# A change to a kernel

A Trainium2 kernel in Tile for eight cores. Each change is traced through the code before it is run; then its result is given, and at the end why.

## The inputs

From the reference program:

~~~python
kernel_name = 'mk_adj_preln_d4_adj_r2_753952'
~~~

The reference program's inputs, by name, type and shape, before any split over the cores:

~~~text
x: bfloat16 [1354, 256]
adj: bfloat16 [1354, 1354]
L0_gnn_Wq: bfloat16 [256, 256]
L0_gnn_bq: bfloat16 [256]
L0_gnn_Wk: bfloat16 [256, 256]
L0_gnn_bk: bfloat16 [256]
L0_gnn_Wv: bfloat16 [256, 256]
L0_gnn_bv: bfloat16 [256]
L1_gnn_W_sa: bfloat16 [256, 256]
L1_gnn_a_sa: bfloat16 [1, 512]
L1_gnn_W_gcnb: bfloat16 [256, 256]
L1_gnn_b_gcnb: bfloat16 [256]
L1_gnn_Wa: bfloat16 [1, 512]
L1_gnn_ba: bfloat16 [1]
L1_gnn_Wb: bfloat16 [1, 512]
L1_gnn_bb: bfloat16 [1]
L2_gnn_W: bfloat16 [256, 256]
L2_gnn_b: bfloat16 [256]
L3_gnn_W: bfloat16 [256, 256]
L3_gnn_U: bfloat16 [256, 256]
~~~

## The kernel

This version passes the check below. Parts that the changes do not touch are left out, as marked.

~~~python
import numpy as np
import ml_dtypes
import concourse.bass as bass
from concourse import mybir
BF = mybir.dt.bfloat16
F32 = mybir.dt.float32
AF = mybir.ActivationFunctionType
OP = mybir.AluOpType
AX = mybir.AxisListType
N, D, NC = 1354, 256, 8
Q = 170
NT = (96, 74)
WT = (96, 80)
NCH = (6, 5)
C0 = (0, 6)
C = 11
BIG = 1.0e30
VW = 258
BANKS = ((0, 3), (3, 3), (6, 3), (9, 2))
TBANKS = (((0, 5), (5, 5), (10, 1)), ((0, 6), (6, 5)))
ALL = [list(range(NC))]
def input_shard_spec():
    return {}
# ... lines 24 to 37 left out
def kernel(tc, ins, outs):
    with tc.manual_schedule():
        _body(tc, ins, outs)
def _body(tc, ins, outs):
# ... lines 42 to 50 left out
    def within(v, lo, hi):
        return nc.s_assert_within(v, lo, hi, skip_runtime_bounds_check_because=why)
# ... lines 53 to 55 left out
    with tc.sbuf_pool(name="sb", bufs=1) as sb, tc.psum_pool(name="ps", bufs=1) as ps:
        def S(shape, dt, name):
            return sb.tile(shape, dt, name=name)
        def bank(name, dt=F32):
            return ps.tile([128, 512 if dt == F32 else 1024], dt, name=name, tag="st", bufs=5)
        def small(name, dt=F32):
            return ps.tile([128, 512 if dt == F32 else 1024], dt, name=name, tag="sm", bufs=3)
# ... lines 63 to 66 left out
        W = {}
        def wtile(nm):
            W[nm] = S([128, 2, D], BF, nm + "_s")
        def loadw(nm, eng):
            if nm not in W:
                wtile(nm)
            eng.dma_start(out=W[nm][:], in_=ins[nm][:, :].rearrange("(k p) f -> p k f", p=128))
        def loadr(nm, n, eng):
            W[nm] = S([1, n], BF, nm + "_s")
            src = ins[nm]
            src = src[:].unsqueeze(0) if len(src.shape) == 1 else src[:, :]
            eng.dma_start(out=W[nm][:], in_=src)
# ... lines 79 to 84 left out
        warm_act = S([1, 2], F32, "warm_act")
        act.activation(warm_act[:, 0:1], warm_src[0:1, 0:1], AF.Exp)
        def warm(n, cols=512):
            w = small("warm")
            for _ in range(n):
                pe.matmul(w[:, 0:cols], warm_src[:, 0:128], warm_src[:, 0:cols], start=True, stop=True)
        loadw("L0_gnn_Wv", act)
        ident = S([128, 128], BF, "ident")
        onesb = S([128, 176], BF, "onesb")
        mhalf = S([128, 2], F32, "mhalf")
        pool.memset(onesb[:], 1.0)
        pool.affine_select(ident[:], onesb[:, 0:128], pattern=[[-1, 128]], compare_op=OP.is_equal,
                           fill=0.0, base=0, channel_multiplier=1)
        pool.memset(mhalf[:], -0.5)
        onesf = S([1, 1], F32, "onesf")
        pool.memset(onesf[:], 1.0)
        ident2 = S([128, 128], BF, "ident2")
        dve.tensor_scalar(ident2[:], ident[:], 2.0, None, OP.mult)
        adjn = S([96, 2, NC * Q], BF, "adjn")
        pool.memset(adjn[:, :, N:NC * Q], 0.0)
        adj = ins["adj"]
        sp.dma_start(out=adjn[0:96, 0, 0:N], in_=adj[bass.ds(row0, 96), :])
# ... lines 107 to 116 left out
        pid16 = S([128, 1], F32, "pid16")
        sp.dma_start(out=pid16[:], in_=pid_d[bass.ds(sp.snap(pid * 128), 128), :])
        hn = [S([96, 2, D], BF, f"hn{i}") for i in range(4)]
        yn = S([96, 2, D], BF, "yn")
        ht = {i: S([128, 2, 176], BF, f"ht{i}") for i in (0, 1, 3)}
        gh = [[S([128, NCH[t], VW if i in (0, 3) else D], BF, f"gh{i}{t}") for t in range(2)] for i in range(4)]
        vn = {i: S([96, 2, D], BF, f"vn{i}") for i in (0, 3)}
        gt0 = [S([128, 2, NC, WT[t]], BF, f"gta{t}") for t in range(2)]
        gt3 = [S([128, 2, NC, WT[t]], BF, f"gtd{t}") for t in range(2)]
        go = [S([NT[t], NC, D], BF, f"go{t}") for t in range(2)]
        vn1 = S([96, 2, VW], BF, "vn1")
        gv1 = [S([128, NCH[t], VW], BF, f"gv1{t}") for t in range(2)]
        srn = S([96, 2], F32, "srn")
        gsr = [S([128, NCH[t], 1], F32, f"gsr{t}") for t in range(2)]
        er = S([96, 2], F32, "er")
        dr = S([96, 2], F32, "dr")
        adjb = [S([96, 2, NC, WT[t]], BF, f"adjb{t}") for t in range(2)]
        pool.memset(ht[0][:, :, Q:176], 0.0)
        for t in range(2):
            pool.memset(adjb[1][:, t, :, 74:80], 0.0)
        pool.memset(hn[0][64:96, 1, :], 0.0)
        pool.memset(vn[0][64:96, 1, :], 0.0)
        for t in range(2):
            pool.memset(gh[0][t][:, :, D:VW], 1.0)
        warm(6)
        shared = [g[:, :, 0:D] for gg in gh for g in gg] + [g[:] for g in gt0 + gt3 + go] + [g[:] for g in gv1 + gsr]
        with tc.collective(replica_groups=ALL, sems=16, shared_outs=shared) as cc:
            sem = list(cc.sems)
            nsem = [0]
            def send(dst, src, pattern, acquire, **sizes):
                s = sem[nsem[0]]
                nsem[0] += 1
                kw = {"sizes": sizes} if sizes else {}
                inc = cc.remote_dma_broadcast_einops(dst, src, remote_sem=s, repeat=pattern, **kw)
                return (s, inc, acquire)
            def send_all(calls):
                s = sem[nsem[0]]
                total, acquires = 0, []
                for f in calls:
                    i0 = nsem[0]
                    _, inc, acq = f()
                    nsem[0] = i0
                    total += inc
                    acquires += acq
                nsem[0] += 1
                return [(s, total, acquires)]
            def arrive(*tokens):
                for s, inc, acquire in tokens:
                    cc.wait_inc(s, inc, acquire=acquire)
            def send_rows(g, h, t):
                w = WT[t]
                return send(g[t][:, :, 0:D], h[0:w, t, :], "R (a c) f -> S (R a) c f", [g[t][:, :, 0:D]], a=16, c=NCH[t])
            def send_t(g, h, t):
                return send(g[t][:], h[:, :, t * 96:t * 96 + WT[t]], "R p k f -> S p k R f", [g[t][:]])
            def key_t(g, k, c):
                t = 0 if c < 6 else 1
                return g[t][:, k].rearrange("p r f -> p (r f)")[:, c - C0[t]::NCH[t]]
            def key_n(g, c):
                t = 0 if c < 6 else 1
                return g[t][:, c - C0[t]]
            ln = {}
            def layernorm(i, src, pre, post, mid=None):
                st, mv, ve, rs, xc = [], [], [], [], []
                ln[i] = (xc, rs)
                for t in range(2):
                    st.append(S([96, 6], F32, f"st{i}{t}"))
                    mv.append(S([96, 2], F32, f"mv{i}{t}"))
                    ve.append(S([96, 1], F32, f"ve{i}{t}"))
                    rs.append(S([96, 1], F32, f"rs{i}{t}"))
                    xc.append(S([96, D], F32, f"xc{i}{t}"))
                def stats(t):
                    dve.bn_stats(st[t][0:NT[t]], src[0:NT[t], t, :])
                def rstd(t):
                    n = NT[t]
                    dve.bn_aggr(mv[t][0:n], st[t][0:n])
                    dve.tensor_scalar(ve[t][0:n], mv[t][0:n, 1:2], 1e-5, None, OP.add)
                    pool.tensor_tensor(rs[t][0:n], ve[t][0:n], mhalf[0:n, 0:1], OP.pow)
                def center(t):
                    n = NT[t]
                    dve.tensor_scalar(xc[t][0:n], src[0:n, t, :], mv[t][0:n, 0:1], 0.0, OP.subtract, OP.max)
                pre(0)
                stats(0)
                rstd(0)
                center(0)
                pre(1)
                stats(1)
                act.mul(hn[i][0:96, 0, :], xc[0][:], rs[0][:])
                send0 = post(0)
                rstd(1)
                if send0:
                    send0()
                center(1)
                if mid:
                    mid()
                dve.tensor_scalar(hn[i][0:74, 1, :], xc[1][0:74], rs[1][0:74], None, OP.mult)
                send1 = post(1)
                if send1:
                    send1()
            def transpose_own(i, t, eng):
                n = NT[t]
                pt = small(f"pt{i}{t}", BF)
                v = pt[:, 0:192].rearrange("p (k f) -> p k f", k=2)
                for k in range(2):
                    pe.transpose(v[:, k, 0:n], hn[i][0:n, t, k * 128:k * 128 + 128], ident[0:n, 0:n])
                dst = ht[i][:, :, t * 96:t * 96 + n]
                if eng is act:
                    act.copy(dst, v[:, :, 0:n])
                else:
                    dve.tensor_copy(dst, v[:, :, 0:n])
            def col_of(row_ap, n, p, off):
                for j in range(n):
                    pe.matmul(p[:, off + j:off + j + 1], row_ap[:, j * 128:(j + 1) * 128], onesb[0:1, 0:1],
                              start=True, stop=True, skip_group_check=True)
            def transpose_w(w, dst, tag, late=False):
                p = small(tag, BF)
                v = p[:, 0:512].rearrange("p (k f) -> p k f", k=2)
                for dk in range(2):
                    for ek in range(2):
                        pe.transpose(v[:, dk, ek * 128:ek * 128 + 128], w[:, ek, dk * 128:dk * 128 + 128], ident[:])
                if late:
                    return lambda: act.copy(dst[:], v)
                act.copy(dst[:], v)
            def matw(lw, rw, dst, scale, tag):
                p = bank(tag)
                v = p[:].rearrange("p (k f) -> p k f", k=2)
                for dk in range(2):
                    for ek in range(2):
                        pe.matmul(v[:, dk, :], lw[:, ek, dk * 128:dk * 128 + 128], rw[:, ek, :],
                                  start=(dk == 0 and ek == 0), stop=(dk == 1 and ek == 1), skip_group_check=True)
                act.mul(dst[:], v, scale)
            def queries(m, hT, t, tag, eng, bias=None):
                n = NT[t]
                p = small(f"{tag}p{t}")
# ... lines 250 to 264 left out
            def values(i, w, t, p):
                n = NT[t]
                for k in range(2):
                    pe.matmul(p[0:n, t * D:t * D + D], ht[i][:, k, t * 96:t * 96 + n], w[:, k, :],
                              start=(t == 0 and k == 0), stop=(k == 1), skip_group_check=True)
            def values_out(i, t, p, eng):
                n = NT[t]
                (act.copy if eng is act else dve.tensor_copy)(vn[i][0:n, t, :], p[0:n, t * D:t * D + D])
# ... lines 273 to 279 left out
            def adj_blocks(t):
                n = NT[t]
                v = adjn[0:n, t, :].rearrange("p (r f) -> p r f", r=NC)
                dve.tensor_copy(adjb[0][0:n, t], v[:, :, 0:96])
                dve.tensor_copy(adjb[1][0:n, t, :, 0:74], v[:, :, 96:Q])
            adjp = [bank(f"adjp{b}", BF) for b in range(4)]
            def adj_tr(b, t):
                c_, nch = BANKS[b]
                n = NT[t]
                for j in range(nch):
                    kt = 0 if c_ + j < 6 else 1
                    src = adjb[kt][0:n, t].rearrange("p r f -> p (r f)")[:, c_ + j - C0[kt]::NCH[kt]]
                    pe.transpose(adjp[b][:, j * Q + t * 96:j * Q + t * 96 + n], src, ident[0:n, 0:n])
            def adj_evac(b, eng):
                c_, nch = BANKS[b]
                d = adjt[:, c_:c_ + nch, :]
                s = adjp[b][:, 0:nch * Q].rearrange("p (c f) -> p c f", f=Q)
                (act.copy if eng is act else dve.tensor_copy)(d, s)
# ... lines 298 to 311 left out
            def mid0():
                adj_blocks(0)
                adj_tr(0, 0)
                adj_tr(1, 0)
                warm(1, 256)
            wv_out = transpose_w(W["L0_gnn_Wv"], wvT, "wvp", True)
            warm(2)
            layernorm(0, xt, lambda t: None, post0, mid0)
            adj_blocks(1)
            act.mul(c0[:], c0p[:, 0:2], 1.0 / 16.0)
# ... lines 322 to 328 left out
            adj_evac(2, dve)
            g0.append(queries(m0, ht[0], 1, "g0", act, c0))
            vp0 = small("vp0")
            for t in range(2):
                values(0, wvT, t, vp0)
            adj_evac(3, act)
            for t in range(2):
                values_out(0, t, vp0, act)
            e_h0 = send_all([lambda t=t: send_rows(gh[0], vn[0], t) for t in range(2)])
            late = ("L1_gnn_W_gcnb", "L3_gnn_W", "L3_gnn_U")
            for nm in late:
                wtile(nm)
                pool.memset(W[nm][:, 0, 0:1], 0.0)
            adjc = S([128, 11, 176], BF, "adjc")
            pool.memset(adjc[:, :, 0:6], 0.0)
            pool.memset(adjc[:, :, 170:176], 1.0)
            pool.memset(adjc[:, 10, :], 0.0)
            diagt = S([128, C, Q], BF, "diagt")
            pool.memset(diagt[:, 0, 0:1], 0.0)
            pool.memset(wcol[:, :, 0:1], 0.0)
            for j, nm in enumerate(("L1_gnn_a_sa", "L1_gnn_Wa", "L1_gnn_Wb")):
                sp.dma_start(out=wcol[:, j, :], in_=ins[nm][:, :].rearrange("o (j p) -> p (o j)", p=128))
            for nm in late:
                loadw(nm, sp)
            loadr("L1_gnn_b_gcnb", D, sp)
            loadr("L2_gnn_b", D, sp)
            sp.dma_start(out=diagt[:], in_=diag_d[:, :, :])
            o7 = sp.snap((pid // 7) * 6)
            dst0 = within(sp.snap(6 - o7), 0, 6)
            colv = adj[:, bass.ds(within(sp.snap(row0 - o7), 0, 1184), Q)]
            sp.dma_start(out=adjc[:, 0:10, bass.ds(dst0, Q)],
                         in_=colv[0:1280, :].rearrange("(c p) i -> p c i", p=128))
            sp.dma_start(out=adjc[0:74, 10, bass.ds(dst0, Q)], in_=colv[1280:1354, :])
            for h in (hn[1], hn[2], vn[3]):
                pool.memset(h[64:96, 1, :], 0.0)
            pool.memset(yn[64:96, 1, :], 0.0)
            pool.memset(ht[3][:, :, Q:176], 0.0)
            pool.memset(vn1[64:96, 1, :], 0.0)
            pool.memset(vn1[:, :, D + 1:VW], 0.0)
            pool.memset(srn[:], 0.0)
            def view(tile, t, nch):
                return tile[:, 0:nch * NT[t]].rearrange("p (c f) -> p c f", f=NT[t])
            def open_bank(tag, t, b, lhs, rhs, pads=False):
                c_, nch = TBANKS[t][b]
                n = NT[t]
                st = bank(f"{tag}{t}{b}")
                v = view(st, t, nch)
                pads = pads and c_ + nch > 6
                if pads:
                    pe.matmul(v, ident[:], padc[:, c_:c_ + nch].unsqueeze(2).to_broadcast([128, nch, n]),
                              start=True, stop=False, skip_group_check=True)
                pe.matmul(v, lhs[:], rhs[:, c_:c_ + nch, t * 96:t * 96 + n], start=not pads, stop=False, skip_group_check=True)
                return v
            def softmax(i, s, g, gt):
                pm = [S([128, 2, NT[t]], BF, f"pm{i}{t}") for t in range(2)]
                nm = [S([NT[t], 1], BF, f"nm{i}{t}") for t in range(2)]
                et = [S([128, C, NT[t]], BF, f"et{i}{t}") for t in range(2)]
                def dots(t, b, j0=0, j1=9):
                    c_, nch = TBANKS[t][b]
                    for j in range(j0, min(j1, nch)):
                        for k in range(2):
                            pe.matmul(s[t][b][:, j, :], key_t(gt, k, c_ + j), g[t][:, k, :],
                                      start=False, stop=(j == nch - 1 and k == 1), skip_group_check=True)
                def top(t, b):
                    dve.tensor_reduce(pm[t][:, b, :], s[t][b].rearrange("p c f -> p f c"), AX.X, OP.max)
                def fold():
                    dve.tensor_tensor(pm[0][:, 0, :], s[0][2][:, 0, :], pm[0][:, 0, :], OP.max)
                def flip(t):
                    p = small(f"mt{i}{t}", BF)
                    for b in range(2):
                        pe.transpose(p[0:NT[t], b * 128:b * 128 + 128], pm[t][:, b, :], ident[:])
                    return p
                def neg(t, p):
                    dve.tensor_reduce(nm[t][:], p[0:NT[t], 0:256], AX.X, OP.max, negate=True)
                def sub(t):
                    n = NT[t]
                    for b, (c_, nch) in enumerate(TBANKS[t]):
                        pe.matmul(s[t][b], nm[t][:].to_broadcast([n, 128]),
                                  ident[0:n, 0:n].unsqueeze(1).to_broadcast([n, nch, n]),
                                  start=False, stop=True, skip_group_check=True)
                def exp(t):
                    for b, (c_, nch) in enumerate(TBANKS[t]):
                        act.activation(et[t][:, c_:c_ + nch, :], s[t][b], AF.Exp)
                return et, dots, top, fold, flip, neg, sub, exp
            def rowsum(tag, et, t):
                p = small(tag)
                for c in range(C):
                    pe.matmul(p[0:NT[t], 0:1], et[:, c, :], onesb[:, 0:1], start=(c == 0), stop=(c == C - 1), skip_group_check=True)
                return p
            def gather(p, g, w, chunks, n, q0=0):
                v = p[:, 0:2 * n].rearrange("p (k f) -> p k f", k=2)
                for c in chunks:
                    for k in range(2):
                        pe.matmul(v[:, k, :], key_n(g, c)[:, k * 128:k * 128 + 128], w[:, c, q0:q0 + n],
                                  start=(c == 0 and k == 0), stop=(c == C - 1), skip_group_check=True)
                return v
            def evac(v, n, name, eng):
                u = S([128, 2, n], BF, name)
                (act.copy if eng is act else dve.tensor_copy)(u[:], v)
                return u
            def attend(p, et, g, t, width, chunks=range(C)):
                n = NT[t]
                for c in chunks:
                    pe.matmul(p[0:n, 0:width], et[t][:, c, :], key_n(g, c)[:, 0:width],
                              start=(c == 0), stop=(c == C - 1), skip_group_check=True)
            def attend_t(tag, p, et, g, den, eng):
                n = NT[1]
                v = gather(small(f"{tag}p"), g, et[1], range(C), n)
                dp = rowsum(f"{tag}d", den[1], 1)
                u = evac(v, n, tag, eng)
                for k in range(2):
                    pe.matmul(p[0:n, k * 128:k * 128 + 128], u[:, k, :], ident[:], start=(k == 0), stop=(k == 1), skip_group_check=True)
                return dp[0:n, 0:1]
            def project(p, u, w, t, start=True):
                n = NT[t]
                for k in range(2):
                    pe.matmul(p[0:n, 0:D], u[:, k, :], w[:, k, :], start=(start and k == 0), stop=(k == 1), skip_group_check=True)
            def open0(t, b):
                s0[t][b] = open_bank("s0", t, b, ident2, adjt, True)
# ... lines 448 to 502 left out
            for m in range(2):
                for k in range(2):
                    pe.matmul(wp[:, D + m:D + m + 1], wsT[:, k, m * 128:m * 128 + 128], wcol[:, 0, k:k + 1],
                              start=(k == 0), stop=(k == 1), skip_group_check=True)
            den0[1] = attend_t("u01", o0[1], et0, gh[0], et0, act)
            act.mul(whl[:, 0, :], wp[:, D:D + 2], 0.99)
            act.mul(wrb[:], wp[0:96, 0:D], -0.99)
# ... lines 510 to 512 left out
            def pre1(t):
                n = NT[t]
                dve.reciprocal(rd0[0:n, t:t + 1], den0[t])
                if t == 1:
                    dot_r(0)
                dve.scalar_tensor_tensor(x1[0:n, t, :], o0[t][0:n, 0:D], rd0[0:n, t:t + 1], xb[0:n, t, :], OP.mult, OP.add)
                if t == 1:
                    dve.scalar_tensor_tensor(whl[:, 1, :], wp[:, D:D + 2], 0.99, whl[:, 0, :], OP.mult, OP.subtract)
            def key_score(t):
                n = NT[t]
                dve.tensor_tensor(srn[0:n, t:t + 1], dr[0:n, t:t + 1], ln[1][1][t][0:n], OP.mult)
            def scaled_values(t):
                n = NT[t]
                act.activation(er[0:96, t:t + 1], srn[0:96, t:t + 1], AF.Exp, scale=1.0 / 99.0)
                p = small(f"vp1{t}")
                for k in range(2):
                    pe.matmul(p[0:n, 0:D], ht[1][:, k, t * 96:t * 96 + n], W["L1_gnn_W_sa"][:, k, :], start=(k == 0), stop=(k == 1))
                act.mul(vn1[0:n, t, 0:D], p[0:n, 0:D], er[0:n, t:t + 1])
            def post1(t):
                if t == 0:
                    key_score(0)
                    act.copy(cnt[0:1, 0, 0:Q], cnt_p[0:1, 0:Q])
                    e_h1.append(send_rows(gh[1], hn[1], t))
                    transpose_own(1, t, act)
                    slope(t)
                    scaled_values(t)
            slb = bank("slb")
            def slope(t):
                n = NT[t]
                for hl in range(2):
                    for k in range(2):
                        pe.matmul(slb[:, t * 96:t * 96 + n], whl[:, hl, k:k + 1].to_broadcast([128, 128]), ht[1][:, k, t * 96:t * 96 + n],
                                  start=(hl == 0 and k == 0), stop=(hl == 1 and k == 1), skip_group_check=True)
            dot_s = S([96, D], F32, "dot_s")
            def dot_r(t):
                n = NT[t]
                dve.scalar_tensor_tensor(dot_s[0:n, :], ln[1][0][t][0:n], 1.0, wrb[0:n, :], OP.mult, OP.mult, accum_out=dr[0:n, t:t + 1])
            cnt_p = small("cntp")
            for c in range(C):
                pe.matmul(cnt_p[0:1, 0:Q], onesb[:, 0:1], at[:, c, :], start=(c == 0), stop=(c == C - 1), skip_group_check=True)
            cnt = S([1, 2, 176], F32, "cnt")
            pool.memset(cnt[:], 1.0)
            b2f = S([1, D], F32, "b2f")
            pool.tensor_copy(b2f[:], W["L2_gnn_b"][:])
            pb = [bank("pb0"), small("pb1")]
            for t in range(2):
                n = NT[t]
                pe.matmul(pb[t][0:n, 0:D], onesb[0:1, 0:n], W["L1_gnn_b_gcnb"][:, :], start=True, stop=False, skip_group_check=True)
            warm(1)
            e_s = []
            def mid1():
                dot_r(1)
                key_score(1)
                e_s.extend(send_all([lambda t=t: send(gsr[t][:], srn[0:WT[t], t:t + 1], "R (a c) f -> S (R a) c f", [gsr[t][:]], a=16, c=NCH[t])
                                     for t in range(2)]))
            layernorm(1, x1, pre1, post1, mid1)
            e_h1.append(send_rows(gh[1], hn[1], 1))
            tt_p = bank("ttp")
            arrive(e_h1[0])
            gather(tt_p, gh[1], adjt, range(0, 1), Q)
            transpose_own(1, 1, act)
            gather(tt_p, gh[1], adjt, range(1, 3), Q)
            slope(1)
            scaled_values(1)
            pool.tensor_copy(vn1[:, :, D], er[:])
            e_v1 = [send(gv1[t][:], vn1[0:WT[t], t, :], "R (a c) f -> S (R a) c f", [gv1[t][:]], a=16, c=NCH[t]) for t in range(2)]
            x1h = S([96, 2, D], F32, "x1h")
            for t in range(2):
                n = NT[t]
                pool.tensor_scalar(x1h[0:n, t, :], x1[0:n, t, :], 0.5, None, OP.add)
            gather(tt_p, gh[1], adjt, range(3, 6), Q)
            arrive(e_h1[1])
            ttv = gather(tt_p, gh[1], adjt, range(6, C), Q)
            wk = S([128, C, Q], F32, "wk")
            et1 = S([128, C, Q], BF, "et1")
            gth = S([96, 4], F32, "gth")
            el = S([96, 2], F32, "el")
            def span(x, t, b):
                c_, nch = TBANKS[t][b]
                return x[t][:, c_:c_ + nch, :]
            arrive(*e_s)
            pa = [bank("pa0"), bank("pa1")]
            def attend1(t, chunks):
                n = NT[t]
                for c in chunks:
                    pe.matmul(pa[t][0:n, 0:D + 1], et1[:, c, t * 96:t * 96 + n], key_n(gv1, c)[:, 0:D + 1],
                              start=(c == 0), stop=(c == C - 1), skip_group_check=True)
            def branch_b(t):
                n = NT[t]
                for k in range(2):
                    pe.matmul(pb[t][0:n, 0:D], tt[:, k, t * 96:t * 96 + n], W["L1_gnn_W_gcnb"][:, k, :],
                              start=False, stop=(k == 1), skip_group_check=True)
            def scores1(b):
                c_, nch = BANKS[b]
                for c in range(c_, c_ + nch):
                    kt = 0 if c < 6 else 1
                    dve.scalar_tensor_tensor(wk[:, c, :], slb[:, 0:Q], gsr[kt][:, c - C0[kt], :], m1[:, c, :], OP.subtract, OP.max)
            def exp1(b):
                c_, nch = BANKS[b]
                act.activation(et1[:, c_:c_ + nch, :], wk[:, c_:c_ + nch, :], AF.Exp, scale=-1.0)
            for b in range(4):
                scores1(b)
            ac = S([128, 11, 176], BF, "ac")
            dve.tensor_scalar(ac[:], adjc[:], 0.0, None, OP.not_equal)
            s3 = S([128, C, Q], BF, "s3")
            def s3_bank(b):
                c_, nch = BANKS[b]
                dve.scalar_tensor_tensor(s3[:, c_:c_ + nch, :], diagt[:, c_:c_ + nch, :], pid16[:, 0:1],
                                         adjt[:, c_:c_ + nch, :], OP.is_equal, OP.add)
            s3_bank(0)
            exp1(0)
            tt = evac(ttv, Q, "tts", act)
            exp1(1)
            gate_p = small("gatep")
            for t in range(2):
                n = NT[t]
                for k in range(2):
                    pe.matmul(gate_p[0:n, t * 4 + 2:t * 4 + 3], ht[1][:, k, t * 96:t * 96 + n], whl[:, 0, k:k + 1],
                              start=(t == 0 and k == 0), stop=(k == 1), skip_group_check=True)
                pe.matmul(gate_p[0:n, t * 4:t * 4 + 2], onesb[0:1, 0:n], gb_r[:], start=False, stop=False, skip_group_check=True)
                for k in range(2):
                    pe.matmul(gate_p[0:n, t * 4:t * 4 + 2], ht[1][:, k, t * 96:t * 96 + n], wg[:, 2 + k, :],
                              start=False, stop=False, skip_group_check=True)
            for t in range(2):
                n = NT[t]
                for k in range(2):
                    pe.matmul(gate_p[0:n, t * 4:t * 4 + 2], tt[:, k, t * 96:t * 96 + n], wg[:, k, :],
                              start=False, stop=(k == 1), skip_group_check=True)
            arrive(e_v1[0])
            attend1(0, range(0, 6))
            branch_b(0)
            branch_b(1)
            attend1(1, range(0, 6))
            exp1(2)
            exp1(3)
            for t in range(2):
                n = NT[t]
                dve.tensor_scalar(gth[0:n, 2 * t:2 * t + 1], gate_p[0:n, 4 * t:4 * t + 1], -60.0, None, OP.max)
                act.activation(gth[0:n, 2 * t + 1:2 * t + 2], gate_p[0:n, 4 * t + 1:4 * t + 2], AF.Tanh, scale=0.5)
                act.activation(el[0:n, t:t + 1], gate_p[0:n, 4 * t + 2:4 * t + 3], AF.Exp, scale=1.0 / 99.0)
            for t in range(2):
                n = NT[t]
                act.activation(gth[0:n, 2 * t:2 * t + 1], gth[0:n, 2 * t:2 * t + 1], AF.Exp, scale=-1.0)
            for t in range(2):
                n = NT[t]
                dve.tensor_scalar(gth[0:n, 2 * t + 1:2 * t + 2], gth[0:n, 2 * t + 1:2 * t + 2], 0.5, 0.5, OP.mult, OP.add)
            for t in range(2):
                n = NT[t]
                dve.tensor_scalar(el[0:n, t:t + 1], el[0:n, t:t + 1], 1e-5, None, OP.mult)
                dve.tensor_scalar(gth[0:n, 2 * t:2 * t + 1], gth[0:n, 2 * t:2 * t + 1], 1.0, None, OP.add)
            yb = S([96, 2, D], F32, "yb")
            y1 = S([96, 2, D], F32, "y1")
            th = [S([96, D], F32, f"th{t}") for t in range(2)]
            x2 = S([96, 2, D], F32, "x2")
            ca = S([96, 2], F32, "ca")
            def y_b(t):
                n = NT[t]
                dve.tensor_scalar(yb[0:n, t, :], pb[t][0:n, 0:D], gth[0:n, 2 * t + 1:2 * t + 2], None, OP.mult)
            def scale_a(t, pa):
                n = NT[t]
                dve.tensor_scalar(ca[0:n, t:t + 1], pa[0:n, D:D + 1], el[0:n, t:t + 1], gth[0:n, 2 * t:2 * t + 1], OP.add, OP.mult)
                dve.reciprocal(ca[0:n, t:t + 1], ca[0:n, t:t + 1])
            def y_a(t, pa):
                n = NT[t]
                dve.scalar_tensor_tensor(y1[0:n, t, :], pa[0:n, 0:D], ca[0:n, t:t + 1], yb[0:n, t, :], OP.mult, OP.add)
                act.activation(th[t][0:n, :], y1[0:n, t, :], AF.Tanh, scale=0.5)
            arrive(e_v1[1])
            attend1(0, range(6, C))
            attend1(1, range(6, C))
            for t in range(2):
                y_b(t)
            for t in range(2):
                scale_a(t, pa[t])
                y_a(t, pa[t])
            def pre2(t):
                n = NT[t]
                dve.scalar_tensor_tensor(x2[0:n, t, :], th[t][0:n, :], 0.5, x1h[0:n, t, :], OP.mult, OP.add)
            def post2(t):
                e_h2.append(send_rows(gh[2], hn[2], t))
            deg_p = bank("degp")
            for c in range(11):
                pe.matmul(deg_p[0:1, 0:Q], onesb[:, 0:1], ac[:, c, 6:176], start=(c == 0), stop=(c == 10), skip_group_check=True)
            act.copy(cnt[0:1, 1, 0:Q], deg_p[0:1, 0:Q])
            w3T = S([128, 2, D], BF, "w3T")
            transpose_w(W["L3_gnn_W"], w3T, "w3p")
            warm(2)
            deg4 = small("deg4")
            for t in range(2):
                n = NT[t]
                pe.matmul(deg4[0:n, t:t + 1], cnt[0:1, 1, t * 96:t * 96 + n], onesf[:], start=True, stop=True, skip_group_check=True)
            warm(2)
            layernorm(2, x2, pre2, post2)
            rdeg = S([96, 2], F32, "rdeg")
            for t in range(2):
                dve.reciprocal(rdeg[0:NT[t], t:t + 1], deg4[0:NT[t], t:t + 1])
            for b in range(1, 4):
                s3_bank(b)
            nb3 = S([128, C, Q], BF, "nb3")
            dve.tensor_scalar(nb3[:], s3[:], 0.0, -BIG, OP.is_le, OP.mult)
            t1T = S([128, 2, D], BF, "t1T")
            matw(W["L3_gnn_U"], w3T, t1T, 1.0, "t1p")
            o2 = [bank("o20"), bank("o21")]
            for t in range(2):
                pe.matmul(o2[t][0:NT[t], 0:D], cnt[0:1, 0, t * 96:t * 96 + NT[t]], b2f[:], start=True, stop=False, skip_group_check=True)
            m3 = S([128, 2, D], BF, "m3")
            matw(t1T, w3T, m3, 1.0, "m3p")
            u2p = [small("u2p0"), small("u2p1")]
            arrive(e_h2[0])
            for t in range(2):
                gather(u2p[t], gh[2], at, range(0, 6), NT[t], t * 96)
            arrive(e_h2[1])
            u2v = [gather(u2p[t], gh[2], at, range(6, C), NT[t], t * 96) for t in range(2)]
            u2 = [evac(u2v[0], 96, "u20", act), evac(u2v[1], 74, "u21", dve)]
            for t in range(2):
                project(o2[t], u2[t], W["L2_gnn_W"], t, False)
            x3 = S([96, 2, D], F32, "x3")
            def pre3(t):
                n = NT[t]
                dve.scalar_tensor_tensor(x3[0:n, t, :], o2[t][0:n, 0:D], rdeg[0:n, t:t + 1], x2[0:n, t, :], OP.mult, OP.add)
            g3 = []
            def post3(t):
                transpose_own(3, t, act)
                if t == 0:
                    s3b[1].append(open_bank("s3", 1, 1, ident, nb3))
                    warm(1, 256)
                else:
                    warm(2, 256)
                g3.append(queries(m3, ht[3], t, "g3", act if t == 0 else dve))
                if t == 0:
                    warm(1)
                return lambda: e_t3.append(send_t(gt3, ht[3], t))
            s3b = [[open_bank("s3", 0, b, ident, nb3) for b in range(3)], [open_bank("s3", 1, 0, ident, nb3)]]
            warm(5)
            layernorm(3, x3, pre3, post3)
            vp3 = small("vp3")
            for t in range(2):
                values(3, W["L3_gnn_W"], t, vp3)
            for t in range(2):
                values_out(3, t, vp3, act)
            e_h3 = send_all([lambda t=t: send_rows(gh[3], vn[3], t) for t in range(2)])
            et3, dots, top, fold, flip, neg, sub, exp = softmax(3, s3b, g3, gt3)
            arrive(e_t3[0])
            dots(0, 0)
            top(0, 0)
            dots(1, 0)
            top(1, 0)
            arrive(e_t3[1])
            dots(0, 2)
            fold()
# ... lines 762 to 776 left out
            for t in range(2):
                for b, (c_, nch) in enumerate(TBANKS[t]):
                    dve.tensor_tensor(span(es3, t, b), span(et3, t, b), s3[:, c_:c_ + nch, t * 96:t * 96 + NT[t]], OP.mult)
            arrive(*e_h3)
# ... lines 781 to 799 left out
~~~

## The check

Each version is built for the chip and then run in the instruction-level simulator with its race detector on. The run must end, and the outputs must be finite and agree with the reference within bounds. A version can fail by a data race, a semaphore race, a deadlock, NaN or inf, wrong values, a read of memory that it has not written, or a refusal by the build. The simulator fills memory that was never written with NaN and refuses most reads of bytes that still belong to an earlier tile. Tile gives a tile its slot at its first write; tiles of one tag take their slots in the order in which the code first writes them, while other ready work may be reordered; a deadlock over slots is found when the kernel is built.

## Change 1, to the kernel above

~~~diff
--- before.py
+++ after.py
@@ -129,6 +129,8 @@
         srn = S([96, 2], F32, "srn")
         gsr = [S([128, NCH[t], 1], F32, f"gsr{t}") for t in range(2)]
         er = S([96, 2], F32, "er")
+        rs2 = S([96, 2], F32, "rs2")
+        gr2 = [S([128, NCH[t], 1], F32, f"gr2{t}") for t in range(2)]
         dr = S([96, 2], F32, "dr")
         adjb = [S([96, 2, NC, WT[t]], BF, f"adjb{t}") for t in range(2)]
         pool.memset(ht[0][:, :, Q:176], 0.0)
@@ -139,7 +141,7 @@
         for t in range(2):
             pool.memset(gh[0][t][:, :, D:VW], 1.0)
         warm(6)
-        shared = [g[:, :, 0:D] for gg in gh for g in gg] + [g[:] for g in gt0 + gt3 + go] + [g[:] for g in gv1 + gsr]
+        shared = [g[:, :, 0:D] for gg in gh for g in gg] + [g[:] for g in gt0 + gt3 + go] + [g[:] for g in gv1 + gsr + gr2]
         with tc.collective(replica_groups=ALL, sems=16, shared_outs=shared) as cc:
             sem = list(cc.sems)
             nsem = [0]
@@ -366,6 +368,7 @@
             pool.memset(vn1[64:96, 1, :], 0.0)
             pool.memset(vn1[:, :, D + 1:VW], 0.0)
             pool.memset(srn[:], 0.0)
+            pool.memset(rs2[:], 0.0)
             def view(tile, t, nch):
                 return tile[:, 0:nch * NT[t]].rearrange("p (c f) -> p c f", f=NT[t])
             def open_bank(tag, t, b, lhs, rhs, pads=False):
@@ -554,10 +557,11 @@
             pool.memset(cnt[:], 1.0)
             b2f = S([1, D], F32, "b2f")
             pool.tensor_copy(b2f[:], W["L2_gnn_b"][:])
-            pb = [bank("pb0"), small("pb1")]
-            for t in range(2):
-                n = NT[t]
-                pe.matmul(pb[t][0:n, 0:D], onesb[0:1, 0:n], W["L1_gnn_b_gcnb"][:, :], start=True, stop=False, skip_group_check=True)
+            pbb = bank("pb")
+            pb = [pbb[:, 0:D], pbb[:, D:2 * D]]
+            for t in range(2):
+                n = NT[t]
+                pe.matmul(pb[t][0:n, :], onesb[0:1, 0:n], W["L1_gnn_b_gcnb"][:, :], start=(t == 0), stop=False, skip_group_check=True)
             warm(1)
             e_s = []
             def mid1():
@@ -570,7 +574,7 @@
             tt_p = bank("ttp")
             arrive(e_h1[0])
             gather(tt_p, gh[1], adjt, range(0, 1), Q)
-            transpose_own(1, 1, act)
+            transpose_own(1, 1, dve)
             gather(tt_p, gh[1], adjt, range(1, 3), Q)
             slope(1)
             scaled_values(1)
@@ -585,8 +589,6 @@
             ttv = gather(tt_p, gh[1], adjt, range(6, C), Q)
             wk = S([128, C, Q], F32, "wk")
             et1 = S([128, C, Q], BF, "et1")
-            gth = S([96, 4], F32, "gth")
-            el = S([96, 2], F32, "el")
             def span(x, t, b):
                 c_, nch = TBANKS[t][b]
                 return x[t][:, c_:c_ + nch, :]
@@ -600,95 +602,131 @@
             def branch_b(t):
                 n = NT[t]
                 for k in range(2):
-                    pe.matmul(pb[t][0:n, 0:D], tt[:, k, t * 96:t * 96 + n], W["L1_gnn_W_gcnb"][:, k, :],
+                    pe.matmul(pb[t][0:n, :], tt[:, k, t * 96:t * 96 + n], W["L1_gnn_W_gcnb"][:, k, :],
                               start=False, stop=(k == 1), skip_group_check=True)
             def scores1(b):
                 c_, nch = BANKS[b]
                 for c in range(c_, c_ + nch):
                     kt = 0 if c < 6 else 1
                     dve.scalar_tensor_tensor(wk[:, c, :], slb[:, 0:Q], gsr[kt][:, c - C0[kt], :], m1[:, c, :], OP.subtract, OP.max)
-            def exp1(b):
-                c_, nch = BANKS[b]
-                act.activation(et1[:, c_:c_ + nch, :], wk[:, c_:c_ + nch, :], AF.Exp, scale=-1.0)
-            for b in range(4):
-                scores1(b)
-            ac = S([128, 11, 176], BF, "ac")
-            dve.tensor_scalar(ac[:], adjc[:], 0.0, None, OP.not_equal)
             s3 = S([128, C, Q], BF, "s3")
             def s3_bank(b):
                 c_, nch = BANKS[b]
                 dve.scalar_tensor_tensor(s3[:, c_:c_ + nch, :], diagt[:, c_:c_ + nch, :], pid16[:, 0:1],
                                          adjt[:, c_:c_ + nch, :], OP.is_equal, OP.add)
-            s3_bank(0)
-            exp1(0)
-            tt = evac(ttv, Q, "tts", act)
-            exp1(1)
+            def exp1(b):
+                c_, nch = BANKS[b]
+                act.activation(et1[:, c_:c_ + nch, :], wk[:, c_:c_ + nch, :], AF.Exp, scale=-1.0)
+            def rank_one(t, chunks):
+                n = NT[t]
+                for c in chunks:
+                    for k in range(2):
+                        pe.matmul(u1v[:, k, :], key_n(gv1, c)[:, k * 128:k * 128 + 128], et1[:, c, 96:Q],
+                                  start=(c == 0 and k == 0), stop=(c == C - 1), skip_group_check=True)
+                    pe.matmul(gate_p[0:n, 16:17], et1[:, c, 96:Q], key_n(gv1, c)[:, D:D + 1],
+                              start=False, stop=(c == C - 1), skip_group_check=True)
+            gth = S([96, 4], F32, "gth")
+            el = S([96, 2], F32, "el")
             gate_p = small("gatep")
-            for t in range(2):
-                n = NT[t]
-                for k in range(2):
-                    pe.matmul(gate_p[0:n, t * 4 + 2:t * 4 + 3], ht[1][:, k, t * 96:t * 96 + n], whl[:, 0, k:k + 1],
-                              start=(t == 0 and k == 0), stop=(k == 1), skip_group_check=True)
-                pe.matmul(gate_p[0:n, t * 4:t * 4 + 2], onesb[0:1, 0:n], gb_r[:], start=False, stop=False, skip_group_check=True)
-                for k in range(2):
-                    pe.matmul(gate_p[0:n, t * 4:t * 4 + 2], ht[1][:, k, t * 96:t * 96 + n], wg[:, 2 + k, :],
-                              start=False, stop=False, skip_group_check=True)
-            for t in range(2):
-                n = NT[t]
-                for k in range(2):
-                    pe.matmul(gate_p[0:n, t * 4:t * 4 + 2], tt[:, k, t * 96:t * 96 + n], wg[:, k, :],
-                              start=False, stop=(k == 1), skip_group_check=True)
-            arrive(e_v1[0])
-            attend1(0, range(0, 6))
-            branch_b(0)
-            branch_b(1)
-            attend1(1, range(0, 6))
-            exp1(2)
-            exp1(3)
-            for t in range(2):
-                n = NT[t]
-                dve.tensor_scalar(gth[0:n, 2 * t:2 * t + 1], gate_p[0:n, 4 * t:4 * t + 1], -60.0, None, OP.max)
-                act.activation(gth[0:n, 2 * t + 1:2 * t + 2], gate_p[0:n, 4 * t + 1:4 * t + 2], AF.Tanh, scale=0.5)
-                act.activation(el[0:n, t:t + 1], gate_p[0:n, 4 * t + 2:4 * t + 3], AF.Exp, scale=1.0 / 99.0)
-            for t in range(2):
-                n = NT[t]
-                act.activation(gth[0:n, 2 * t:2 * t + 1], gth[0:n, 2 * t:2 * t + 1], AF.Exp, scale=-1.0)
-            for t in range(2):
-                n = NT[t]
-                dve.tensor_scalar(gth[0:n, 2 * t + 1:2 * t + 2], gth[0:n, 2 * t + 1:2 * t + 2], 0.5, 0.5, OP.mult, OP.add)
-            for t in range(2):
-                n = NT[t]
-                dve.tensor_scalar(el[0:n, t:t + 1], el[0:n, t:t + 1], 1e-5, None, OP.mult)
-                dve.tensor_scalar(gth[0:n, 2 * t:2 * t + 1], gth[0:n, 2 * t:2 * t + 1], 1.0, None, OP.add)
+            u1p = small("u1p")
+            u1v = u1p[:, 0:148].rearrange("p (k f) -> p k f", k=2)
             yb = S([96, 2, D], F32, "yb")
             y1 = S([96, 2, D], F32, "y1")
             th = [S([96, D], F32, f"th{t}") for t in range(2)]
             x2 = S([96, 2, D], F32, "x2")
             ca = S([96, 2], F32, "ca")
+            def gates_own(t):
+                n = NT[t]
+                for k in range(2):
+                    pe.matmul(gate_p[0:n, t * 4 + 2:t * 4 + 3], ht[1][:, k, t * 96:t * 96 + n], whl[:, 0, k:k + 1],
+                              start=(t == 0 and k == 0), stop=(k == 1), skip_group_check=True)
+                pe.matmul(gate_p[0:n, t * 4:t * 4 + 2], onesb[0:1, 0:n], gb_r[:], start=False, stop=False, skip_group_check=True)
+                for k in range(2):
+                    pe.matmul(gate_p[0:n, t * 4:t * 4 + 2], ht[1][:, k, t * 96:t * 96 + n], wg[:, 2 + k, :],
+                              start=False, stop=False, skip_group_check=True)
+            def gates_sum(t):
+                n = NT[t]
+                for k in range(2):
+                    pe.matmul(gate_p[0:n, t * 4:t * 4 + 2], tt[:, k, t * 96:t * 96 + n], wg[:, k, :],
+                              start=False, stop=(k == 1), skip_group_check=True)
             def y_b(t):
                 n = NT[t]
-                dve.tensor_scalar(yb[0:n, t, :], pb[t][0:n, 0:D], gth[0:n, 2 * t + 1:2 * t + 2], None, OP.mult)
-            def scale_a(t, pa):
-                n = NT[t]
-                dve.tensor_scalar(ca[0:n, t:t + 1], pa[0:n, D:D + 1], el[0:n, t:t + 1], gth[0:n, 2 * t:2 * t + 1], OP.add, OP.mult)
+                dve.tensor_scalar(yb[0:n, t, :], pb[t][0:n, :], gth[0:n, 2 * t + 1:2 * t + 2], None, OP.mult)
+            def scale_a(t, den):
+                n = NT[t]
+                dve.tensor_scalar(ca[0:n, t:t + 1], den, el[0:n, t:t + 1], gth[0:n, 2 * t:2 * t + 1], OP.add, OP.mult)
                 dve.reciprocal(ca[0:n, t:t + 1], ca[0:n, t:t + 1])
-            def y_a(t, pa):
-                n = NT[t]
-                dve.scalar_tensor_tensor(y1[0:n, t, :], pa[0:n, 0:D], ca[0:n, t:t + 1], yb[0:n, t, :], OP.mult, OP.add)
+            def y_a(t):
+                n = NT[t]
+                dve.scalar_tensor_tensor(y1[0:n, t, :], pa[t][0:n, 0:D], ca[0:n, t:t + 1], yb[0:n, t, :], OP.mult, OP.add)
                 act.activation(th[t][0:n, :], y1[0:n, t, :], AF.Tanh, scale=0.5)
+            scores1(0)
+            scores1(1)
+            scores1(2)
+            for t in range(2):
+                gates_own(t)
+            exp1(0)
+            tt = evac(ttv, Q, "tts", act)
+            exp1(1)
+            arrive(e_v1[0])
+            attend1(0, range(0, 3))
+            for t in range(2):
+                gates_sum(t)
+            branch_b(0)
+            attend1(0, range(3, 6))
+            branch_b(1)
+            rank_one(1, range(0, 6))
+            for t in range(2):
+                n = NT[t]
+                dve.tensor_scalar(gth[0:n, 2 * t:2 * t + 1], gate_p[0:n, 4 * t:4 * t + 1], -60.0, None, OP.max)
+            exp1(2)
+            for t in range(2):
+                n = NT[t]
+                act.activation(gth[0:n, 2 * t + 1:2 * t + 2], gate_p[0:n, 4 * t + 1:4 * t + 2], AF.Tanh, scale=0.5)
+                act.activation(el[0:n, t:t + 1], gate_p[0:n, 4 * t + 2:4 * t + 3], AF.Exp, scale=1.0 / 99.0)
+                act.activation(gth[0:n, 2 * t:2 * t + 1], gth[0:n, 2 * t:2 * t + 1], AF.Exp, scale=-1.0)
+            scores1(3)
+            exp1(3)
+            for t in range(2):
+                n = NT[t]
+                dve.tensor_scalar(gth[0:n, 2 * t + 1:2 * t + 2], gth[0:n, 2 * t + 1:2 * t + 2], 0.5, 0.5, OP.mult, OP.add)
+                dve.tensor_scalar(el[0:n, t:t + 1], el[0:n, t:t + 1], 1e-5, None, OP.mult)
+                dve.tensor_scalar(gth[0:n, 2 * t:2 * t + 1], gth[0:n, 2 * t:2 * t + 1], 1.0, None, OP.add)
             arrive(e_v1[1])
             attend1(0, range(6, C))
-            attend1(1, range(6, C))
+            rank_one(1, range(6, C))
             for t in range(2):
                 y_b(t)
-            for t in range(2):
-                scale_a(t, pa[t])
-                y_a(t, pa[t])
-            def pre2(t):
+            scale_a(0, pa[0][0:96, D:D + 1])
+            y_a(0)
+            u1 = evac(u1v, 74, "u1", act)
+            for k in range(2):
+                pe.matmul(pa[1][0:74, k * 128:k * 128 + 128], u1[:, k, :], ident[:], start=(k == 0), stop=(k == 1), skip_group_check=True)
+            scale_a(1, gate_p[0:74, 16:17])
+            st2, mv2, ve2 = [[S([96, w], F32, f"{nm}2{t}") for t in range(2)] for nm, w in (("st", 6), ("mv", 2), ("ve", 1))]
+            def x2_of(t):
                 n = NT[t]
                 dve.scalar_tensor_tensor(x2[0:n, t, :], th[t][0:n, :], 0.5, x1h[0:n, t, :], OP.mult, OP.add)
-            def post2(t):
-                e_h2.append(send_rows(gh[2], hn[2], t))
+            def stats2(t):
+                dve.bn_stats(st2[t][0:NT[t]], x2[0:NT[t], t, :])
+            def rows2(t):
+                n, w = NT[t], WT[t]
+                dve.bn_aggr(mv2[t][0:n], st2[t][0:n])
+                dve.tensor_scalar(hn[2][0:n, t, :], x2[0:n, t, :], mv2[t][0:n, 0:1], 0.0, OP.subtract, OP.max)
+                dve.tensor_scalar(ve2[t][0:n], mv2[t][0:n, 1:2], 1e-5, None, OP.add)
+                def scales():
+                    pool.tensor_tensor(rs2[0:n, t:t + 1], ve2[t][0:n], mhalf[0:n, 0:1], OP.pow)
+                    return send(gr2[t][:], rs2[0:w, t:t + 1], "R (a c) f -> S (R a) c f", [gr2[t][:]], a=16, c=NCH[t])
+                e_h2.extend(send_all([lambda: send_rows(gh[2], hn[2], t), scales]))
+            x2_of(0)
+            y_a(1)
+            stats2(0)
+            rows2(0)
+            x2_of(1)
+            stats2(1)
+            rows2(1)
+            ac = S([128, 11, 176], BF, "ac")
+            dve.tensor_scalar(ac[:], adjc[:], 0.0, None, OP.not_equal)
             deg_p = bank("degp")
             for c in range(11):
                 pe.matmul(deg_p[0:1, 0:Q], onesb[:, 0:1], ac[:, c, 6:176], start=(c == 0), stop=(c == 10), skip_group_check=True)
@@ -701,14 +739,9 @@
                 n = NT[t]
                 pe.matmul(deg4[0:n, t:t + 1], cnt[0:1, 1, t * 96:t * 96 + n], onesf[:], start=True, stop=True, skip_group_check=True)
             warm(2)
-            layernorm(2, x2, pre2, post2)
             rdeg = S([96, 2], F32, "rdeg")
             for t in range(2):
                 dve.reciprocal(rdeg[0:NT[t], t:t + 1], deg4[0:NT[t], t:t + 1])
-            for b in range(1, 4):
-                s3_bank(b)
-            nb3 = S([128, C, Q], BF, "nb3")
-            dve.tensor_scalar(nb3[:], s3[:], 0.0, -BIG, OP.is_le, OP.mult)
             t1T = S([128, 2, D], BF, "t1T")
             matw(W["L3_gnn_U"], w3T, t1T, 1.0, "t1p")
             o2 = [bank("o20"), bank("o21")]
@@ -717,12 +750,19 @@
             m3 = S([128, 2, D], BF, "m3")
             matw(t1T, w3T, m3, 1.0, "m3p")
             u2p = [small("u2p0"), small("u2p1")]
-            arrive(e_h2[0])
-            for t in range(2):
-                gather(u2p[t], gh[2], at, range(0, 6), NT[t], t * 96)
-            arrive(e_h2[1])
-            u2v = [gather(u2p[t], gh[2], at, range(6, C), NT[t], t * 96) for t in range(2)]
-            u2 = [evac(u2v[0], 96, "u20", act), evac(u2v[1], 74, "u21", dve)]
+            ats = S([128, C, Q], BF, "ats")
+            u2v = [None, None]
+            for kt, chunks in enumerate((range(0, 6), range(6, C))):
+                arrive(e_h2[kt])
+                for c in chunks:
+                    dve.tensor_scalar(ats[:, c, :], at[:, c, :], gr2[kt][:, c - C0[kt], :], None, OP.mult)
+                    for t in range(2):
+                        u2v[t] = gather(u2p[t], gh[2], ats, range(c, c + 1), NT[t], t * 96)
+            for b in range(4):
+                s3_bank(b)
+            nb3 = S([128, C, Q], BF, "nb3")
+            dve.tensor_scalar(nb3[:], s3[:], 0.0, -BIG, OP.is_le, OP.mult)
+            u2 = [evac(u2v[0], 96, "u20", act), evac(u2v[1], 74, "u21", act)]
             for t in range(2):
                 project(o2[t], u2[t], W["L2_gnn_W"], t, False)
             x3 = S([96, 2, D], F32, "x3")
~~~

### Trace

1. Hunks, in diff order:
 - New `rs2` [96,2] F32, and `gr2` [128,6,1] and [128,5,1]; `gr2` joins `shared`.
 - `pool.memset(rs2[:], 0.0)`.
 - `pb` becomes two halves of one "st" bank, with `start=(t == 0)`; the "sm" tile pb1 goes.
 - `transpose_own(1, 1, dve)` replaces act.
 - `gth`/`el` move down, and the `ac` and `s3_bank` work moves later.
 - `rank_one` replaces `attend1(1, ...)`. It writes `u1p` (tag "sm") and `gate_p` column 16; `u1` is evacuated and multiplied by `ident` into `pa[1]`.
 - Gates are split into `gates_own` and `gates_sum`.
 - `layernorm(2)` is replaced by `x2_of`, `stats2`, `rows2`, which send unscaled rows plus `rs2` under one semaphore per t.
 - `ats` = `at` times `gr2`, gathered chunk by chunk. `u21` moves to act.

2. Does the shared `pb` bank keep its bias? Columns 0:256 and 256:512 of fp32 fill 2048 B, one bank. At t=0 the bias matmul has start True on 96 rows, which clears the written bits of the whole bank in quadrants 0 to 2. At t=1 start is False on 74 rows, and the same three quadrants have clear bits at columns 256:512, so it overwrites (the Trainium skill's PSUM page states this idiom for groups with disjoint columns). `branch_b` then has start False and adds. No later start=True lands in that bank. Both halves hold bias plus product.

3. `gate_p` column 16: `gates_own(0)` k=0 starts with 96 rows and clears quadrants 0 to 2. All later gate matmuls are start False. `rank_one` at c=0 writes [0:74, 16:17] where bits are clear, so it overwrites; c=1..10 add. c=5 ends the first call and c=6..10 come in the second, with no start between. The operands are `et1[:, c, 96:Q]` [128,74] and `key_n(gv1,c)[:, D:D+1]` [128,1], giving [74,1]. This is the denominator that `pa[1]` column D used to hold, and `scale_a(1, gate_p[0:74, 16:17])` reads it.

4. Between the two `rank_one` calls DVE and ACT read columns 0, 1, 2, 4, 5, 6 of the same bank. Could PE collide with them? It is one tile, and Tile orders accesses by two engines to one bank of a tensor, so PE's c=6 write waits for those reads. Their column groups are finished by `gates_sum` with stop at k=1. The reads precede `rank_one(1, range(6, C))` in code, so no cycle arises: they need only work already issued.

5. `u1p`: 148 fp32 columns. c=0,k=0 starts; c=0,k=1 overwrites on clear bits; the rest add. `u1` is [128,2,74] bf16. The `pa[1]` matmul has lhsT `u1[:,k,:]` [128,74] and rhs `ident` [128,128], giving [74,128]. k=0 starts and k=1 overwrites columns 128:256. `y_a(1)` reads only 0:256; column 256 of `pa[1]`, now never written, has lost its reader too, since `scale_a` takes `den`.

6. PSUM slots, tag "st", five: first writes run pb, slb (slope(0)), ttp, pa0, pa1. Five live, none needing a sixth. `degp` comes next. pb is freed by `y_b`, slb by `scores1(3)`, ttp by `tt`, all of which precede it without needing PE work after `degp`. t1p, o20, o21 and m3p then follow frees of the others.

7. Tag "sm", three: pt11 and vp11 are evacuated by DVE and ACT, then gatep and u1p are held, w3p takes the third. The next warm needs gatep or another free; gatep's last reader is `scale_a(1)`, which waits for PE work issued earlier. deg4 is freed by `rdeg`, issued on DVE before the `ats` loop, and u2p0 and u2p1 find room. The old pb1 held a slot from its bias matmul to `y_b(1)`, so pressure has eased up to the first write of u1p.

8. Can queues lock? DVE now copies pt11 before `scores1`. That waits on PE behind `arrive(e_h1[0])`. Each core sends e_h1[0] in `post1(0)`, and e_s in `mid1`, both ahead of that copy on DVE. Next: DVE `scores1(0..2)`, then the max on `gate_p`, which needs PE through c=5 of `rank_one`. That needs only exp1(0), exp1(1) and e_v1[0]. ACT exp1(2) needs scores1(2), already issued. exp1(3) needs scores1(3), behind the max. PE's c=9,10 need exp1(3). Every edge points backwards. Later: ACT Tanh(0) after y_a(0), then u1 evacuation, PE into `pa[1]`, DVE x2_of(0), y_a(1); again forward.

9. Who writes `gr2` before it is read? `send(gr2[t][:], rs2[0:w, t:t+1], ... a=16, c=NCH[t])`: 8×16=128 partitions, 6 or 5 columns from 96 or 80 rows, the same shape as the `gsr` send. Rows 74..79 of column 1 come from the `rs2` memset. Rows 64:96 of `hn[2]` at t=1 are memset, then 0:74 written. So the pad keys in rows 74..79 carry zero rows and zero scale.

10. Semaphore for e_h2: `send_all` sends both under one `s`, sums the increments and concatenates the acquires, consuming one index per t. Two indices in all, as before. The list returned has one token, so `e_h2[0]` and `e_h2[1]` exist after two `extend` calls; the definition of `e_h2` is in left-out lines, but the removed `append` used it as a list. `arrive(e_h2[kt])` waits for the sum, which both transfers must complete to reach. The acquire names `gh[2][kt]` and `gr2[kt]`, so the PE gather and the DVE multiply are both covered.

11. Arithmetic: rstd is positive, so relu(x−mean)·rstd summed over `at` equals relu(x−mean) against `at`·rstd by key. `ats` scales per partition (p,c), the key index used by `key_n`. Old `hn[2]` had the rstd inside one bf16 rounding; now `ats` is rounded as well, which is small. Start flags in the one-chunk gathers: c=0,k=0 only, for each t in its own tile. `cnt_p`, which sums `at`, is unaffected.

12. Names: `st20`, `mv20`, `ve20` match those of the removed `layernorm(2)`, now made once. `tt`, `u1v`, `gate_p`, `gth`, `el` are all assigned before the calls that use them. Pool's `pow` touches only SBUF. `tensor_scalar` with a PSUM input has its scalars in SBUF, with one PSUM tensor. `s3_bank` runs for all four banks before `nb3`. `ac` is written before the `deg_p` matmuls.

13. Space: `ats` adds 3740 B per partition and `u1` 296 B; the two removed `xc` tiles return 2048 B. Growth is small; the total cannot be formed from the printed lines.

14. Weighing: no fault was met. The riskiest new access is `gate_p` column 16, accumulated across reads of the same bank; it is closed by the single `start=(t == 0 and k == 0)` covering quadrants 0 to 2 and by Tile's bank ordering. What remains open is the builder's treatment of one wait acquiring tiles for two engines. The forecast is a pass.

Verdict before the run: it passes the check (chance of passing: 80 in 100).

### Result

The version passed the check.

## Why change 1 passed

A near version read memory that it had not written, or went out of bounds:

~~~text
concourse.bass_interp.WorkerFailure: Worker process crashed during simulation: 1 (exit code 1), 2 (exit code 1), 5 (exit code 1), 8 (exit code 1)
Worker 1 raised RuntimeError: Attempt to read data for sbuf tensor wk_650 (id: 118) accessed memory that's uninitialized
(The other workers' errors are in this exception's `raised`, and on stderr.)
~~~

From that version to this one:

~~~diff
--- before.py
+++ after.py
@@ -661,4 +661,7 @@
                 dve.scalar_tensor_tensor(y1[0:n, t, :], pa[t][0:n, 0:D], ca[0:n, t:t + 1], yb[0:n, t, :], OP.mult, OP.add)
                 act.activation(th[t][0:n, :], y1[0:n, t, :], AF.Tanh, scale=0.5)
+            scores1(0)
+            scores1(1)
+            scores1(2)
             for t in range(2):
                 gates_own(t)
@@ -674,7 +677,4 @@
             branch_b(1)
             rank_one(1, range(0, 6))
-            scores1(0)
-            scores1(1)
-            scores1(2)
             for t in range(2):
                 n = NT[t]
~~~

The place that could most easily break is the order of `scores1` against `exp1`. The change moves the definitions and calls around, and `wk` has no writer but `scores1`. In this version `scores1(0)`, `scores1(1)` and `scores1(2)` stand before `exp1(0)`, and `scores1(3)` stands before `exp1(3)`. Each bank of `wk` (chunks 0–2, 3–5, 6–8, 9–10) is therefore written by DVE before ACT reads it, and Tile turns the traced write-then-read into a semaphore wait.

The near version had the three calls after `rank_one(1, range(0, 6))`, so `exp1(0)` and `exp1(1)` were traced with no earlier write of `wk`. Nothing made ACT wait, and the message names just that: "sbuf tensor wk_650 ... accessed memory that's uninitialized". The rule comes from the message and the code: a read takes its dependency from writes already issued in the code, not from later ones.

The other new reads are closed as well. `gr2` is read by DVE after `arrive(e_h2[kt])`, whose acquires hold both `gh[2][kt]` and `gr2[kt]`; the wait binds this core's later accesses to those buffers. `pb` and `gate_p` each have one start, on 96 rows, before any other group in the bank.

On a chip. No chip run of this version is shown, and a pass in the simulator leaves that open.

The trace in hindsight. The forecast was right, but the deciding order was only half tested. Step 8 says "exp1(3) needs scores1(3)" and "exp1(2) needs scores1(2), already issued", as queue edges; for `exp1(0)` and `exp1(1)` it states no writer of `wk`. Step 12 lists names assigned before use and omits `wk`.

Step 8's later order holds: the `u1` evacuation and its matmuls stand before `x2_of(0)`, as it says. Its "needs only exp1(0), exp1(1) and e_v1[0]" is too narrow: `gates_sum` and `branch_b` stand ahead of `rank_one` on PE and need `tt`, and through it `e_h1[1]`; both come earlier in the code, so no cycle follows.

Step 4 is false for columns 2 and 6 of `gate_p`: their groups end in `gates_own`, not in `gates_sum`. Step 6's "Five live" overcounts: the last reads of ttp, slb and pb (`tt`, `scores1(3)`, `y_b`) stand before the first write of pa1. Neither slip touches the forecast.

Step 14's doubt, "one wait acquiring tiles for two engines", is settled: the `wait_inc` in `arrive`, as called here, holds no engine, and later reads of either buffer wait. Step 10 leaned on the left-out definition of `e_h2`. Steps 6 and 7 assumed which slots were free at entry; the build's success settles that.

To carry over. When a change reorders calls that write and read one tile through helper functions, list for each reading call the writing call of the same slice and check that it stands earlier in the code.
